# A change to a kernel

A Trainium2 kernel in raw Bass. Each change is traced through the code before it is run; then its result is given, and at the end why.

## The inputs

From the reference program:

~~~python
kernel_name = 'mk_gnn_preln_d4_gnn_r16_7fd9a1'
~~~

The reference program's inputs, by name, type and shape:

~~~text
x: float32 [6250, 256]
src: int32 [100000]
dst: int32 [100000]
edge_type_2: int32 [100000]
L0_gnn_W_in: float32 [256, 256]
L0_gnn_b_in: float32 [256]
L0_gnn_W_agg: float32 [3, 256, 256]
L0_gnn_W_self: float32 [3, 256, 256]
L0_gnn_b_hid: float32 [3, 256]
L0_gnn_W_out: float32 [256, 256]
L0_gnn_b_out: float32 [256]
L1_gnn_W: float32 [256, 256]
L1_gnn_att_src: float32 [8, 32]
L1_gnn_att_dst: float32 [8, 32]
L1_gnn_bias: float32 [256]
L1_gnn_gamma: float32 [256]
L1_gnn_beta: float32 [256]
L2_gnn_W0: float32 [256, 256]
L2_gnn_b0: float32 [256]
L2_gnn_g0: float32 [256]
L2_gnn_beta0: float32 [256]
L2_gnn_W1: float32 [256, 256]
L2_gnn_b1: float32 [256]
L2_gnn_g1: float32 [256]
L2_gnn_beta1: float32 [256]
L3_gnn_W_rel: float32 [2, 256, 256]
L3_gnn_b_rel: float32 [2, 256]
L3_gnn_W_ih: float32 [1024, 256]
L3_gnn_b_ih: float32 [1024]
L3_gnn_b_hh: float32 [1024]
L3_gnn_W1: float32 [128, 256]
L3_gnn_b1: float32 [128]
L3_gnn_W2: float32 [128, 128]
L3_gnn_b2: float32 [128]
L3_gnn_W3: float32 [256, 128]
L3_gnn_b3: float32 [256]
~~~

## The kernel

This version passes the check below. Parts that the changes do not touch are left out, as marked.

~~~python
from contextlib import ExitStack
import concourse.bass as bass
from concourse import mybir
F32 = mybir.dt.float32
I32 = mybir.dt.int32
I16 = mybir.dt.int16
BF16 = mybir.dt.bfloat16
ALU = mybir.AluOpType
ACT = mybir.ActivationFunctionType
AX = mybir.AxisListType.X
P = 128
LN_EPS = 1e-5
SLOPE = 0.2
def build(nc, io, out):
    N, D = io["x"].shape
    E = io["src"].shape[0]
    HEADS, DH = io["L1_gnn_att_src"].shape
    T = -(-N // P)
    NP = T * P
    C = -(-E // P)
    EP = C * P
    STEPS = C + T - 1
    U = 10
    HALF = U // 2
    TURNS = STEPS // U
    assert TURNS * U == STEPS
    SB = -(-(STEPS + HALF) // P)
    B = 7
    K = T // B
    assert K * B == T
    GW = D + HEADS
# ... lines 32 to 35 left out
    Q = D // P
    ctx = ExitStack()
    with ctx:
        def sb(name, shape, dt=F32):
            return ctx.enter_context(nc.sbuf_tensor(name, shape, dt))
        sems = {}
        def sem(name):
            if name not in sems:
                sems[name] = ctx.enter_context(nc.semaphore(name))
            return sems[name]
        def dram(name, shape, dt=F32):
            return nc.dram_tensor(name, shape, dt).ap()
# ... lines 48 to 66 stand in the diff
        onehot_t = sb("onehot_t", [P, HALF, P])
        hbuf = sb("hbuf", [P, B, D])
        hT = sb("hT", [P, B * Q, P])
        tbuf = sb("tbuf", [P, B, GW])
        xb = sb("xb", [P, B, D])
# ... lines 72 to 77 left out
        ident = sb("ident", [P, P])
# ... lines 79 to 85 stand in the diff
        rstd = sb("rstd", [P, B])
        nmr = sb("nmr", [P, B])
        a_own = sb("a_own", [P, T, HEADS])
        dst_tab = sb("dst_tab", [P, T, 2 * HEADS])
# ... lines 90 to 99 left out
        bn_sum = sb("bn_sum", [P, D])
        bn_a = sb("bn_a", [P, D])
# ... lines 102 to 114 stand in the diff
        key_tile = place(C, BF16)
        is_tile = place(C, I16)
        running = place(C)
        all_ones = place(C)
# ... lines 119 to 121 left out
        SLOTS = 17
# ... lines 123 to 133 left out
        chunk_row = place(C)[0:1, :]
# ... lines 135 to 140 stand in the diff
        psT = psum[:, 0:4, :].rearrange("p b (f c) -> p (b f) c", c=P)
        BANKS = 4
        GB = HALF
# ... lines 144 to 163 left out
        W, R, NLOADS = {}, {}, {}
        for ph, (ws, rs) in LOADS.items():
# ... lines 166 to 183 left out
        def row(ph, name, n=D):
            return pbuf[:, R[ph, name]:R[ph, name] + n]
        def over_batch(ap):
            return ap.unsqueeze(1).broadcast_to([P, B, ap.shape[1]])
        def heads(ap):
# ... lines 189 to 203 stand in the diff
        FREE = BANKS - 1
        def count(units, k, unit, items=1, j=None):
            before = 0
            for names in units.values():
                if unit in names:
                    at = before * K + names.index(unit)
                    return k * (len(names) * items) + (at * items + (items if j is None else j + 1))
                before += len(names)
        ORDER = [BY_DST if ph in ("l2", "s1") else BY_SRC for ph in PASSES]
        GAT = PASSES.index("l2")
        HALVES, FIRST, TAIL = STEPS // HALF, 2, 4
        GAT_TURNS = (HALVES - FIRST - TAIL) // 4
        assert FIRST + 4 * GAT_TURNS + TAIL == HALVES
        ONEHOTS = [g * (STEPS + HALF) - (HALF if g > GAT else 0) for g in range(len(PASSES))]
        def filled(g, h):
            n = -(-(HALVES - h) // 4)
            return (TURNS * (g - (g > GAT)) if h < 2 else 0) + (n if g > GAT else 0)
        def slot_sem(r, u):
            return sem(f"gathered{r * HALF + u}") if r < 2 else sem(f"gathered_half{r}")
        def gat_halves(eng, half, tiles=None):
            def run(n0, count, at):
# ... lines 225 to 235 stand in the diff
            step(K - 1, False)
        @block.sync
        def _(sp):
            def load_params(ph):
                ws, rs = LOADS[ph]
                done = sem(ph + "_params")
# ... lines 242 to 250 left out
            def rows(ap, k, first=0):
                return tiled(ap)[:, bass.ds(k * B + first, B), :]
# ... lines 253 to 260 left out
            sp.dma_start(res[N:NP, :], zrows[0:NP - N, :]).then_inc(sem("stored"), 16)
# ... lines 262 to 267 left out
            def step_tiles(o):
                sp.wait_ge(sem("tile_i"), o + 1)
# ... lines 270 to 276 stand in the diff
            sp.dma_start(xb[:], rows(res, 0)).then_inc(sem("in_x"), 16)
            step_tiles(BY_DST)
            def first(k, more):
                if more:
# ... lines 281 to 296 stand in the diff
            chunk_ends(BY_SRC)
            step_tiles(BY_SRC)
# ... lines 299 to 305 stand in the diff
                if more:
                    sp.wait_ge(sem("l2_rstored"), k * 16 + 16)
                    sp.dma_start(rb[:], rows(res, k + 1)).then_inc(sem("l2_r"), 16)
                sp.wait_ge(sem("taken_act"), count(TABLES, k, "l2_tab", B))
                sp.dma_start(rows(gat_table, k), tbuf[:]).then_inc(sem("stored"), 16)
# ... lines 311 to 318 left out
            def ga(k, more):
                sp.wait_ge(sem("ga_x2"), k * B + B)
                sp.dma_start(rows(res, k), xb[:]).then_inc(sem("ga_rstored"), 16)
# ... lines 322 to 328 stand in the diff
            sp.wait_ge(sem("mm"), U + STEPS * (GAT + 1))
            sp.dma_start(tbuf[:], rows(gat_table, 0)).then_inc(sem("ga_xh"), 16)
            sp.dma_start(rb[:], rows(res, 0)).then_inc(sem("ga_r"), 16)
# ... lines 332 to 343 left out
                    sp.dma_start(rows(rel_table, k, r * T), tbuf2 if r else tbuf[:, :, 0:D]).then_inc(sem("stored"), 16)
# ... lines 345 to 351 left out
            sp.wait_ge(sem("summed"), GB + len(PASSES) * STEPS)
# ... lines 353 to 370 left out
        def _(pool):
# ... lines 372 to 405 left out
            with pool.Fori(1, SORT_TURNS) as i:
# ... lines 407 to 417 stand in the diff
                        pool.reg_add(gat_puts[r], gat_puts[r], 1)
                        for u in range(HALF):
                            nc.gpsimd.indirect_dma_start(
                                out=gat_ring[r][:, u, :], out_offset=None, in_=gat_table,
                                in_offset=bass.IndirectOffsetOnAxis(ap=idx_slot[:, r * HALF + u:r * HALF + u + 1], axis=0)
# ... lines 423 to 429 stand in the diff
                        pool.reg_add(halves[h], halves[h], 1)
                        for u in range(h * HALF, (h + 1) * HALF):
                            nc.gpsimd.indirect_dma_start(
                                out=ring[:, u, 0:D], out_offset=None, in_=tab,
                                in_offset=bass.IndirectOffsetOnAxis(ap=idx_slot[:, u:u + 1], axis=0)).then_inc(sem(f"gathered{u}"), 16)
            pool.wait_ge(sem("idx_ready"), sum((pool.snap(r) for r in halves[1:] + gat_puts), pool.snap(halves[0])))
# ... lines 436 to 442 stand in the diff
                        pe.wait_ge(sem("taken_dve"), FREE + count(PRODUCTS, k, ready, B, j))
                    else:
                        pe.wait_ge(sem(ready), k * B + (j + 1))
                    pe.wait_ge(sem("acts_hT"), count(TRANSPOSED, k, unit, B, j))
                    for q in range(kt):
                        last = nc.tensor.transpose(psum[:, j % BANKS, q * P:(q + 1) * P], src[:, j, q * P:(q + 1) * P], ident[:])
                    last.then_inc(sem("acts_T"), 1)
                def product(j):
                    pe.wait_ge(sem("acts_hT"), FREE + count(TRANSPOSED, k, hT_of or unit, B, j))
                    pe.wait_ge(sem("taken_dve"), count(PRODUCTS, k, unit, B, j))
                    for q in range(kt):
                        last = nc.tensor.matmul(psum[:, 4 + j % BANKS, 0:n], hT[:, j * Q + q, :], w(q),
                                                start=(q == 0), stop=(q == kt - 1))
                    last.then_inc(sem("product"), 1)
                for j in range(B):
                    if not hT_of:
                        if j == 0:
                            transposed(0)
                        if j + 1 < B:
                            transposed(j + 1)
# ... lines 463 to 476 stand in the diff
                for b in range(2):
                    last = nc.tensor.matmul(psum[:, b, 0:HC], ones[0:1, :], bound_row[:, b * HC:(b + 1) * HC], start=True, stop=True)
# ... lines 479 to 483 left out
                        pe.wait_ge(sem("edge_T_read"), 2 * o + 1)
# ... lines 485 to 487 left out
                pe.wait_ge(sem("edge_T_read"), 2 * o + 2)
# ... lines 489 to 495 left out
            with pe.Fori(0, K) as k:
                unit(k, "in_u", cols(W["in", "W_in"], D), D, "in_h")
# ... lines 498 to 509 stand in the diff
                unit(k, "l2_u", cols(W["l2", "W_out"], D), D, "l2_h")
                unit(k, "l2_tab", cols(W["l2", "W_gat"], GW + HEADS), GW + HEADS, "l2_ln_h")
            pe.wait_ge(sem("amax"), 1)
            nc.tensor.transpose(psum[0:HEADS, 0, 0:P], amax[:], ident[:]).then_inc(sem("amax_T"), 1)
            pe.wait_ge(sem("gdiag"), 1)
# ... lines 515 to 530 stand in the diff
                    pass
                else:
# ... lines 533 to 539 stand in the diff
                ahead = not isinstance(n, int) or n + 2 < HALVES
# ... lines 541 to 544 left out
                    pe.wait_ge(sem("summed"), n * HALF + (STEPS * g + v + 1))
                    nc.tensor.matmul(psum[:, v, 0:GW], onehot[:, r * HALF + v, :], gat_ring[r][:, v, :],
                                     start=True, stop=True).then_inc(sem("mm"), 1)
                if ahead:
# ... lines 549 to 556 stand in the diff
                    for j in range(B):
# ... lines 558 to 566 left out
                pe.wait_ge(sem(ph + "_params"), 16 * NLOADS[ph])
# ... lines 568 to 586 left out
        def _(act):
            def take_T(k, unit, kt=Q, table=None, n=D, also=None):
                def rows(j):
                    if j == 0:
                        act.wait_ge(sem("stored"), k * 16 + 16 * STORED[table])
                    act.wait_ge(sem("product"), count(PRODUCTS, k, unit, B, j))
                    nc.scalar.copy(tbuf[:, j, 0:n], psum[:, 4 + j % BANKS, 0:n]).then_inc(sem("taken_act"), 1)
# ... lines 594 to 602 left out
            def take_tab(k, ph, n=D, also=None):
                take_T(k, ph + "_tab", Q, ph, n, also)
# ... lines 605 to 611 left out
            def on_tiles(k, ready, to, of, func, done, n=D, tiles=range(B)):
                for j in tiles:
                    if ready in PRODUCT_UNITS:
                        act.wait_ge(sem("taken_dve"), FREE + count(PRODUCTS, k, ready, B, j))
                    else:
                        act.wait_ge(sem(ready), k * B + (j + 1))
                    nc.scalar.activation(to[:, j, 0:n], of[:, j, 0:n], func).then_inc(sem(done), 1)
            def put_indices(i, h, g, idx):
# ... lines 620 to 629 stand in the diff
                    for f in range(0, SB, 4):
                        n = min(4, SB - f)
                        last = nc.scalar.copy(to[:, f * P:(f + n) * P], psT[:, f:f + n, :].rearrange("p f c -> p (f c)"))
                    last.then_inc(sem("edge_T_read"), 1)
            step_tables(BY_DST)
            with act.Fori(0, K) as k:
                ln_relu(k, "in", "in_h")
# ... lines 637 to 648 stand in the diff
                ln_relu(k, "l2", "l2_ln_h")
# ... lines 650 to 732 left out
                take_T(k, "fi_3", 1)
# ... lines 734 to 740 stand in the diff
            norms = {ph: dve.alloc_register("norms_" + ph) for names in NORMS.values() for ph in names}
# ... lines 742 to 746 left out
            def once(ins):
                once_n[0] += 1
                then(ins, "dve_once", once_n[0])
# ... lines 750 to 767 left out
            def take(k, unit, f, also=None):
                for j in range(B):
                    if unit.endswith("_tab"):
                        dve.wait_ge(sem("taken_act"), count(TABLES, k, unit, B, j))
                    else:
                        dve.wait_ge(sem("product"), count(PRODUCTS, k, unit, B, j))
                    f(j, psum[:, 4 + j % BANKS, :]).then_inc(sem("taken_dve"), 1)
                    if also:
                        also(j)
            def copied(to, of):
                return V.tensor_scalar(to, of, 1.0, None, op0=ALU.mult)
            def own_at(k, j):
                return own[:, bass.ds(k * B + j, 1), :].rearrange("p t c -> p (t c)")
            def mean_and_own(k, ph, tiles=range(B)):
                for j in tiles:
                    t = bass.ds(k * B + j, 1)
                    V.scalar_tensor_tensor(out=xb[:, j, :], in0=acc[:, t, 0:D].rearrange("p t c -> p (t c)"), scalar=rdeg[:, t],
                                           in1=own_at(k, j), op0=ALU.mult, op1=ALU.add).then_inc(sem(ph + "_pre"), 1)
            def make_onehot(g, step, u):
                V.tensor_scalar(onehot[:, u, :], iota_row[:], node_loc[:, ORDER[g], bass.ds(step, 1)], None,
                                op0=ALU.is_equal).then_inc(sem("onehot"), 1)
            def add_sums(step, g, bank, tile, w, wait=True):
# ... lines 790 to 821 stand in the diff
# ... lines 822 to 837 left out
            HC = C // 2
# ... lines 839 to 852 left out
            def step_tables(o):
# ... lines 854 to 858 left out
                for s in range(SB):
# ... lines 860 to 865 stand in the diff
                                     accum_out=counts[:, bass.ds(t, 1)]), "counts", t + 1)
# ... lines 867 to 877 left out
# ... lines 878 to 883 stand in the diff
                def f(k):
                    return lambda j, ps: V.tensor_tensor(own_at(k, j), ps[:, D:2 * D], row(ph, "b_hid"), ALU.add)
                return f
            dve.wait_ge(sem("in_params"), 16 * NLOADS["in"])
            with dve.Fori(0, K) as k:
# ... lines 889 to 891 left out
                take(k, "in_u", lambda j, ps: V.tensor_tensor(hbuf[:, j, :], ps[:, 0:D], row("in", "b_in"), ALU.add))
# ... lines 893 to 908 stand in the diff
                for q in range(Q):
                    n = a * Q + q
                    once(V.tensor_tensor(xb[:, n, :], wbuf[:, q, wg:wg + D], row("l2", name), ALU.mult))
# ... lines 912 to 914 left out
            def logits(k):
                def f(j, ps):
                    t = bass.ds(k * B + j, 1)
                    copied(a_own[:, t, :].rearrange("p t h -> p (t h)"), ps[:, D:GW])
                    return copied(dst_tab[:, t, 0:HEADS].rearrange("p t h -> p (t h)"), ps[:, GW:GW + HEADS])
                return f
            def l2(k, more):
                dve.wait_ge(sem("l2_r"), k * 16 + 16)
                then(V.tensor_tensor(rb[:], rb[:], over_batch(row("l2", "b_out")), ALU.add), "l2_rb", k + 1)
# ... lines 924 to 927 left out
                take(k, "l2_u", lambda j, ps: V.tensor_tensor(xb[:, j, :], ps[:, 0:D], rb[:, j, :], ALU.add), stats)
# ... lines 929 to 946 left out
            V.scalar_tensor_tensor(out=dmax, in0=dmax, scalar=SLOPE, in1=dmax, op0=ALU.mult, op1=ALU.max).then_inc(sem("dst_tab"), 1)
# ... lines 948 to 965 left out
            def gat_half(n, r, tiles):
# ... lines 967 to 977 left out
                if not isinstance(n, int) or n + 3 < HALVES:
# ... lines 979 to 992 stand in the diff
# ... lines 993 to 1009 left out
                V.tensor_tensor(acc[:, t, 0:D], xb[:], over_batch(row("ga", "bias")), ALU.add).then_inc(sem("bs_rows"), 1)
# ... lines 1011 to 1025 left out
            once(V.tensor_tensor(bn_a[:], bn_a[:], row("ga", "gamma"), ALU.mult))
            once(V.tensor_tensor(bn_b[:], bn_mean[:], bn_a[:], ALU.mult))
            once(V.tensor_tensor(bn_b[:], row("ga", "beta"), bn_b[:], ALU.subtract))
# ... lines 1029 to 1032 left out
                then(V.tensor_tensor(xb[:, j, :], xb[:, j, :], rb[:, j, :], ALU.add), "ga_x2", n)
# ... lines 1034 to 1054 left out
                dve.wait_ge(sem(ph + "_pre"), k * B + (j + 1))
# ... lines 1056 to 1085 left out
                    take(k, f"s1_u{r}", lambda j, ps: V.tensor_tensor(u[:, j, 0:D], ps[:, 0:D], row("s1", f"b{r}"), ALU.add),
                         None if not more else (lambda j: pre_stats(k + 1, "s1", j)) if r == 0 else (lambda j: ln_affine(k + 1, "s1", j)))
# ... lines 1088 to 1091 left out
                        dve.wait_ge(sem("stored"), k * 32 + 16 * STORED["s1"])
                    if more and r == 1:
                        dve.wait_ge(sem("s1_r"), k * 16 + 32)
                    take(k, f"s1_v{r}", lambda j, ps: V.tensor_tensor(v[:, j, 0:D], ps[:, 0:D], row("s1", f"b{r}"), ALU.add),
                         (lambda j: x3_stats(k + 1, j)) if more and r == 1 else None)
# ... lines 1097 to 1105 left out
            dve.wait_ge(sem("stored"), 16 * ALL_STORED["s1"])
# ... lines 1107 to 1155 left out
~~~

## The check

Each version is built for the chip and then run in the instruction-level simulator with its race detector on. The run must end, and the outputs must be finite and agree with the reference within bounds. A version can fail by a data race, a semaphore race, a deadlock, NaN or inf, wrong values, a read of memory that it has not written, or a refusal by the build. The simulator fills memory that was never written with NaN and refuses most reads of bytes that still belong to an earlier tile.

## Change 1, to the kernel above

~~~diff
--- before.py
+++ after.py
@@ -48,19 +48,22 @@
         BY_DST, BY_SRC = 0, 1
         recs = [dram("recs_by_dst", (C, P), I32), dram("recs_by_src", (C, P), I32)]
         tile_row_dram = dram("tile_row_dram", (2, SB, P), I16)
-        table = dram("table", (NP, D))
+        SPARE = T
+        tables = [dram(f"table{n}", (NP + P, D)) for n in range(2)]
         gat_table = dram("gat_table", (NP, GW))
         rel_table = dram("rel_table", (2 * NP, D))
         res = dram("res", (NP, D))
         def tiled(ap):
             return ap.rearrange("(t p) c -> p t c", p=P)
-        acc = sb("acc", [P, T, GW])
-        own = sb("own", [P, T, D])
+        acc = sb("acc", [P, T + 1, GW])
+        own = sb("own", [P, T + 2, D])
         idx_by_src = sb("idx_by_src", [P, SB * P], I16)
         idx_rel = sb("idx_rel", [P, SB * P], I16)
         idx_by_dst = sb("idx_by_dst", [P, SB * P], I16)
         node_loc = sb("node_loc", [P, 2, SB * P], BF16)
-        tile_row = sb("tile_row", [1, 2, SB * P], I16)
+        HB = 8
+        turn_row = sb("turn_row", [1, 2, TURNS * 2 * HB], I16)
+        left_row = sb("left_row", [1, 2, 2 * T], I16)
         ring = sb("ring", [P, U, GW])
         idx_slot = sb("idx_slot", [P, 2 * U], I32)
         onehot = sb("onehot", [P, 2 * U, P])
@@ -79,7 +82,7 @@
         ones = sb("ones", [P, P])
         ones_last = sb("ones_last", [P, P])
         part = sb("part", [P, 1])
-        rdeg = sb("rdeg", [P, T])
+        rdeg = sb("rdeg", [P, T + 1])
         st = sb("st", [P, B, 6])
         mv = sb("mv", [P, B, 2])
         sd = sb("sd", [P, B])
@@ -102,13 +105,14 @@
         bn_b = sb("bn_b", [P, D])
         bn_mean = sb("bn_mean", [P, D])
         carrier = sb("carrier", [P, 8])
+        act_carrier = sb("act_carrier", [P, 1])
         acc_flat = acc[:, :, :].rearrange("p t c -> p (t c)")
         at = [0]
         def place(n, dt=F32):
             words = n if dt in (F32, I32) else -(-n // 2)
             ap = acc_flat[:, at[0]:at[0] + words]
             at[0] += words
-            assert at[0] <= T * GW
+            assert at[0] <= (T + 1) * GW
             return ap if dt == F32 else ap.bitcast(dt)[:, 0:n]
         edges = place(3 * C, I32).rearrange("p (a c) -> p a c", a=3)
         rec_sb = [place(C, I32), place(C, I32)]
@@ -135,6 +139,8 @@
         step_no, chunk_f, chunk_c, tile_f, tile_base = (place(SB) for _ in range(5))
         chunk_i = place(SB, I32)
         tile_i = place(SB, I16)
+        tile_row = place(SB * P, I16)[0:1, :]
+        come, done, tiles_read, tiles_same = (place(TURNS + T + 1)[0:1, :] for _ in range(4))
         zrows = xb[:, 0, :]
         before = hbuf[:, 0, 0:P]
         psum = ctx.enter_context(nc.psum_tensor("psum", [P, 8, 512], F32))
@@ -189,15 +195,18 @@
             return ap.rearrange("p (h d) -> p h d", h=HEADS)
         block = ctx.enter_context(nc.Block())
         PASSES = ["in", "l0", "l1", "l2", "ga", "s0", "s1"]
-        STORES = [K] * (len(PASSES) - 1) + [2 * K]
+        SLOT_PHASES = ["l0", "l1"]
+        STORES = [0 if ph in SLOT_PHASES else K for ph in PASSES[:-1]] + [2 * K]
         STORED = {ph: 1 + sum(STORES[:g]) for g, ph in enumerate(PASSES)}
         ALL_STORED = {ph: STORED[ph] + n for ph, n in zip(PASSES, STORES)}
-        ACC_READ = {ph: (ph + "_pre", T) for ph in PASSES} | {"ga": ("ga_x2", T)}
-        TRANSPOSED = {"in": ["in_u", "in_tab"], "l0": ["l0_tab"], "l1": ["l1_tab"], "l2": ["l2_u", "l2_tab"],
+        ACC_READ = {ph: (ph + "_pre", T) for ph in PASSES if ph not in SLOT_PHASES} | {"ga": ("ga_x2", T)}
+        ZEROED = [g for g, ph in enumerate(PASSES) if ph not in SLOT_PHASES]
+        TABLE_OF = [tables[n] for n in (0, 1, 0, 0, 0, 1, 0)]
+        TRANSPOSED = {"in": ["in_u", "in_tab"], "l2": ["l2_u", "l2_tab"],
                       "ga": ["ga_tab"], "s0": ["s0_tab"], "s1": ["s1_u0", "s1_v0", "s1_v1"],
                       "fi": ["fi_i", "fi_1", "fi_2", "fi_3"]}
         PRODUCTS = TRANSPOSED | {"s1": ["s1_u0", "s1_u1", "s1_v0", "s1_v1"], "fi": ["fi_i", "fi_g", "fi_o", "fi_1", "fi_2", "fi_3"]}
-        TABLES = {ph: [ph + "_tab"] for ph in PASSES if ph != "s1"}
+        TABLES = {ph: [ph + "_tab"] for ph in PASSES if ph != "s1" and ph not in SLOT_PHASES}
         NORMS = {"in": ["in"], "l2": ["l2"], "ga": ["ga"], "s0": ["s0"], "s1": ["s1", "s1b"]}
         LN_BIASED = {"in": ["in"], "l2": ["l2"], "ga": ["ga"], "s1": ["s1b"]}
         PRODUCT_UNITS = [u for names in PRODUCTS.values() for u in names]
@@ -225,11 +234,32 @@
                 got = tiles(n0, count) if tiles else None
                 for m in range(count):
                     n = n0 + m
-                    half(n, (at + m) % 4, *([got[m * HALF:(m + 1) * HALF]] if tiles else []))
+                    half(n, (at + m) % 4, *([got[m]] if tiles else []))
             run(0, FIRST, 0)
             with eng.Fori(0, GAT_TURNS) as i:
                 run(i * 4 + FIRST, 4, FIRST)
             run(HALVES - TAIL, TAIL, HALVES - TAIL)
+        TAIL = 3
+        BY_TURNS = T - TAIL
+        NS = TURNS + BY_TURNS + TAIL
+        SLOT_T = {"l0": ["tab"], "l1": ["tab"]}
+        SLOT_P = {"l0": ["tab"], "l1": ["tab"]}
+        BANK_T, BANK_P = 5, 6
+        def slot_count(units, ph, n, unit=None):
+            names = units[ph] if units else [None]
+            before = sum(len(units[p]) if units else 1 for p in SLOT_PHASES[:SLOT_PHASES.index(ph)]) * NS
+            return n * len(names) + (before + names.index(unit) + 1)
+        def more_slots(eng, reg, o, slot, skip, regs=None):
+            eng.load([reg], left_row[0:1, o, 2 * T - 1:2 * T])
+            with eng.If(eng.snap(reg) < BY_TURNS):
+                with eng.Fori(0, BY_TURNS) as m:
+                    if regs:
+                        eng.load(regs, left_row[0:1, o, bass.ds(m * 2, 2)])
+                    slot(m + TURNS, *([eng.snap(r, min_val=0, max_val=SPARE + n) for n, r in enumerate(regs)] if regs else [None, None]))
+            with eng.Else():
+                skip()
+            for j in range(TAIL):
+                slot(TURNS + BY_TURNS + j, BY_TURNS + j, BY_TURNS + j)
         def batches(eng, step):
             with eng.Fori(0, K - 1) as k:
                 step(k, True)
@@ -270,7 +300,7 @@
                 for s in range(SB):
                     sp.dma_start(tile_row_dram[o, s:s + 1, :].rearrange("o p -> p o"), tile_i[:, s:s + 1]).then_inc(sem("tile_out"), 16)
                 sp.wait_ge(sem("tile_out"), 16 * SB * (o + 1))
-                sp.dma_start(tile_row[0:1, o, :], tile_row_dram[o].rearrange("s p -> (s p)").unsqueeze(0)).then_inc(sem("tile_row"), 16)
+                sp.dma_start(tile_row, tile_row_dram[o].rearrange("s p -> (s p)").unsqueeze(0)).then_inc(sem("tile_row"), 16)
             chunk_ends(BY_DST)
             sp.wait_ge(sem("x_copied"), 16)
             sp.wait_ge(sem("stored"), 16)
@@ -281,16 +311,37 @@
                     sp.wait_ge(sem("in_h"), k * B + B)
                     sp.dma_start(xb[:], rows(res, k + 1)).then_inc(sem("in_x"), 16)
                 sp.wait_ge(sem("taken_act"), count(TABLES, k, "in_tab", B))
-                sp.dma_start(rows(table, k), tbuf[:, :, 0:D]).then_inc(sem("stored"), 16)
+                sp.dma_start(rows(tables[0], k), tbuf[:, :, 0:D]).then_inc(sem("stored"), 16)
             def table_out(ph):
                 def step(k, more):
                     sp.wait_ge(sem("taken_act"), count(TABLES, k, ph + "_tab", B))
-                    sp.dma_start(rows(table, k), tbuf[:, :, 0:D]).then_inc(sem("stored"), 16)
+                    sp.dma_start(rows(TABLE_OF[PASSES.index(ph)], k), tbuf[:, :, 0:D]).then_inc(sem("stored"), 16)
                 return step
             def settled(ph):
+                if ph in SLOT_PHASES:
+                    sp.wait_ge(sem("slot_taken"), 1 + slot_count(SLOT_P, ph, NS - 1, SLOT_P[ph][-1]))
+                    return
                 sp.wait_ge(sem("stored"), 16 * ALL_STORED[ph])
                 if ph != "s1":
                     sp.wait_ge(sem("taken_dve"), FREE + count(PRODUCTS, K - 1, ph + "_tab", B))
+            slot_regs = [sp.alloc_register(f"sp_slot{n}") for n in range(2)]
+            def slots_out(ph):
+                g, s = PASSES.index(ph) - 1, SLOT_PHASES.index(ph)
+                def out(n, tile, stored, at):
+                    sp.wait_ge(sem("slot_rows"), slot_count(None, ph, n))
+                    sp.dma_start(tiled(TABLE_OF[g + 1])[:, bass.ds(tile, 1), :], tbuf[:, 0:1, 0:D]).then_inc(sem(stored), 16)
+                    sp.wait_ge(sem(stored), at)
+                    sp.sem_inc(sem("slot_out"), 1)
+                sp.wait_ge(sem("turn_row"), ORDER[g] + 1)
+                with sp.Fori(0, TURNS) as i:
+                    sp.load(slot_regs[0:1], turn_row[0:1, ORDER[g], bass.ds(i * (2 * HB) + HALF, 1)])
+                    out(i, sp.snap(slot_regs[0], min_val=0, max_val=SPARE), "slot_stored", i * 16 + 16 * ((TURNS + TAIL) * s + 1))
+                def slot(n, tile, _):
+                    if isinstance(n, int):
+                        out(n, tile, "slot_stored", 16 * ((TURNS + TAIL) * s + n - BY_TURNS + 1))
+                    else:
+                        out(n, tile, "left_stored", n * 16 + 16 * (BY_TURNS * s + 1 - TURNS))
+                more_slots(sp, slot_regs[0], ORDER[g], slot, lambda: sp.sem_inc(sem("slot_out"), BY_TURNS), slot_regs)
             batches(sp, first)
             for h in range(2):
                 sp.wait_ge(sem(f"scattered{h}"), 16 * SLOTS * SORT_TURNS)
@@ -299,7 +350,7 @@
             for prev, ph in (("in", "l0"), ("l0", "l1")):
                 settled(prev)
                 load_params(ph)
-                batches(sp, table_out(ph))
+                slots_out(ph)
             def l2(k, more):
                 sp.wait_ge(sem("l2_res"), k + 1)
                 sp.dma_start(rows(res, k), rb[:]).then_inc(sem("l2_rstored"), 16)
@@ -322,7 +373,7 @@
                 if more:
                     sp.dma_start(rb[:], rows(res, k + 1)).then_inc(sem("ga_r"), 16)
                 sp.wait_ge(sem("taken_act"), count(TABLES, k, "ga_tab", B))
-                sp.dma_start(rows(table, k), tbuf[:, :, 0:D]).then_inc(sem("stored"), 16)
+                sp.dma_start(rows(tables[0], k), tbuf[:, :, 0:D]).then_inc(sem("stored"), 16)
             settled("l2")
             sp.wait_ge(sem("l2_rstored"), 16 * K)
             load_params("ga")
@@ -407,11 +458,17 @@
                 scatter(i, False)
             step_edges(BY_SRC)
             for g, ph in enumerate(PASSES):
-                pool.wait_ge(*((sem(ACC_READ[ph][0]), ACC_READ[ph][1]) if g > 0 else (sem("edge_T_read"), 4)))
                 if g == 0:
-                    pool.wait_ge(sem("tile_out"), 16 * SB * 2)
-                nc.gpsimd.memset(acc[:], 0.0).then_inc(sem("acc_zero"), 1)
-                pool.wait_ge(sem("stored"), 16 * ALL_STORED[ph])
+                    pool.wait_ge(sem("edge_T_read"), 4)
+                    pool.wait_ge(sem("turn_row"), 2)
+                elif g in ZEROED:
+                    pool.wait_ge(sem(ACC_READ[ph][0]), ACC_READ[ph][1])
+                if g in ZEROED:
+                    nc.gpsimd.memset(acc[:], 0.0).then_inc(sem("acc_zero"), 1)
+                if ph in SLOT_PHASES:
+                    pool.wait_ge(sem("slot_out"), 1 + slot_count(None, ph, NS - 1))
+                else:
+                    pool.wait_ge(sem("stored"), 16 * ALL_STORED[ph])
                 if g == GAT:
                     def gather(n, r):
                         pool.wait_ge(sem("idx_ready"), n + (HALVES * g + 1))
@@ -423,7 +480,7 @@
                             ).then_inc(slot_sem(r, u), 16)
                     gat_halves(pool, gather)
                     continue
-                tab = rel_table if ph == "s1" else table
+                tab = rel_table if ph == "s1" else TABLE_OF[g][0:NP, :]
                 with pool.Fori(0, TURNS) as i:
                     for h in range(2):
                         pool.wait_ge(sem("idx_ready"), i * 2 + (HALVES * g + h + 1))
@@ -436,7 +493,7 @@
             pool.wait_ge(sem("sort_slots"), pool.snap(sorts[0]) + pool.snap(sorts[1]))
         @block.tensor
         def _(pe):
-            regs = [pe.alloc_register(f"pe_tile{u}") for u in range(4 * HALF)]
+            regs = [pe.alloc_register(f"pe_tile{u}") for u in range(4 * HB)]
             def unit(k, unit, w, n, ready=None, src=hbuf, kt=Q, hT_of=None):
                 def transposed(j):
                     if ready in PRODUCT_UNITS:
@@ -463,14 +520,44 @@
                     product(j)
             def cols(at, n):
                 return lambda q: wbuf[:, q, at:at + n]
-            def edge_pass(g, w):
+            def slot_T(ph, unit, ready, src, kt=Q):
+                def f(n, *_):
+                    pe.wait_ge(sem(ready), slot_count(None, ph, n))
+                    pe.wait_ge(sem("slot_hT"), slot_count(SLOT_T, ph, n, unit))
+                    for q in range(kt):
+                        last = nc.tensor.transpose(psum[:, BANK_T, q * P:(q + 1) * P], src[:, q * P:(q + 1) * P], ident[:])
+                    last.then_inc(sem("slot_T"), 1)
+                return f
+            def slot_P(ph, unit, w, cols_n, kt=Q, hT_of=None):
+                def f(n, *_):
+                    pe.wait_ge(sem("slot_hT"), 1 + slot_count(SLOT_T, ph, n, hT_of or unit))
+                    pe.wait_ge(sem("slot_taken"), slot_count(SLOT_P, ph, n, unit))
+                    for q in range(kt):
+                        last = nc.tensor.matmul(psum[:, BANK_P, 0:cols_n], hT[:, q, :], w(q), start=(q == 0), stop=(q == kt - 1))
+                    last.then_inc(sem("slot_P"), 1)
+                return f
+            def edge_pass(g, w, ph=None, slot={}):
+                if ph:
+                    pe.wait_ge(sem(ph + "_params"), 16 * NLOADS[ph])
+                    pe.wait_ge(sem("turn_row"), ORDER[g] + 1)
                 with pe.Fori(0, TURNS) as i:
                     for u in range(U):
+                        if u in slot:
+                            slot[u](i)
                         pe.wait_ge(sem(f"gathered{u}"), i * 16 + 16 * (filled(g, u // HALF) + 1))
                         pe.wait_ge(sem("onehot"), i * U + (ONEHOTS[g] + u + 1))
                         pe.wait_ge(sem("summed"), i * U + (STEPS * g + u + 1))
                         nc.tensor.matmul(psum[:, u % GB, 0:w], onehot[:, u, :], ring[:, u, 0:w],
                                          start=True, stop=True).then_inc(sem("mm"), 1)
+                if ph:
+                    def skip():
+                        for name, units in (("slot_T", SLOT_T), ("slot_P", SLOT_P)):
+                            nc.tensor.matmul(psum[:, BANK_T, 0:1], ident[:], ident[:, 0:1], start=True,
+                                             stop=True).then_inc(sem(name), BY_TURNS * len(units[ph]))
+                    def all_of(n, *tiles):
+                        for u in sorted(slot):
+                            slot[u](n, *tiles)
+                    more_slots(pe, regs[0], ORDER[g], all_of, skip)
             HC = C // 2
             def chunk_bounds(o):
                 pe.wait_ge(sem("bound_row"), o + 1)
@@ -498,12 +585,10 @@
                 unit(k, "in_tab", cols(W["in", "agg"], 2 * D), 2 * D, "in_u")
             chunk_bounds(BY_SRC)
             step_tables(BY_SRC)
-            edge_pass(0, D + 1)
-            for g, ph in ((1, "l0"), (2, "l1")):
-                pe.wait_ge(sem(ph + "_params"), 16 * NLOADS[ph])
-                with pe.Fori(0, K) as k:
-                    unit(k, ph + "_tab", cols(W[ph, "agg"], 2 * D), 2 * D, ph + "_h")
-                edge_pass(g, D)
+            for g, (w, ph) in enumerate(((D + 1, "l0"), (D, "l1"))):
+                edge_pass(g, w, ph, {2: slot_T(ph, "tab", "slot_h", hbuf[:, 0, :]),
+                                     4: slot_P(ph, "tab", cols(W[ph, "agg"], 2 * D), 2 * D)})
+            edge_pass(2, D)
             pe.wait_ge(sem("l2_params"), 16 * NLOADS["l2"])
             pe.wait_ge(sem("w_att"), 2 * Q)
             with pe.Fori(0, K) as k:
@@ -515,16 +600,14 @@
             nc.tensor.matmul(psum[:, 1, 0:HEADS], ones[0:HEADS, :], gdiag[:], start=True, stop=True).then_inc(sem("gmax_mm"), 1)
             g = GAT
             pe.wait_ge(sem("dst_tab"), 1)
-            pe.wait_ge(sem("tile_row"), 32)
             def onehots_T(n, r):
                 pe.wait_ge(sem("onehot"), n * HALF + (ONEHOTS[g] + HALF))
                 for v in range(HALF):
                     last = nc.tensor.transpose(ps_oh[:, v, :], onehot[:, r * HALF + v, :], ident[:])
                 last.then_inc(sem("oh_T"), 1)
             def step_tiles(n, count):
-                some = regs[0:count * HALF]
-                nc.tensor.load(some, tile_row[0:1, BY_DST, bass.ds(n * HALF, count * HALF)])
-                return some
+                nc.tensor.load(regs[0:count * HB], turn_row[0:1, BY_DST, bass.ds(n * HB, count * HB)])
+                return [regs[m * HB:m * HB + HALF] for m in range(count)]
             def logits(n, tiles):
                 pe.wait_ge(sem("oh_t"), n + 1)
                 if isinstance(n, int) and n == 0:
@@ -533,7 +616,7 @@
                     pe.wait_ge(sem("z_less"), n)
                 for v in range(HALF):
                     last = nc.tensor.matmul(ps_log[:, v, :], onehot_t[:, v, :],
-                                            dst_tab[:, bass.ds(nc.tensor.snap(tiles[v]), 1), :].rearrange("p t h -> p (t h)"),
+                                            dst_tab[:, bass.ds(nc.tensor.snap(tiles[v], min_val=0, max_val=T - 1), 1), :].rearrange("p t h -> p (t h)"),
                                             start=True, stop=True)
                 last.then_inc(sem("log_mm"), 1)
             def gat_half(n, r, tiles):
@@ -549,8 +632,9 @@
                     logits(n + 2, tiles)
             for n in range(2):
                 onehots_T(n, n)
-                logits(n, step_tiles(n, 1))
-            gat_halves(pe, gat_half, lambda n, count: step_tiles(n + 2, count))
+                logits(n, step_tiles(n, 1)[0])
+            gat_halves(pe, gat_half, lambda n, count: step_tiles(n + 2, count) if not isinstance(n, int) or n + 2 + count <= HALVES else
+                       step_tiles(n + 2, count - 2) + [None] * 2)
             for bank, (name, items, at) in enumerate((("bs", 1, lambda t, j: acc[:, bass.ds(t, 1), 0:D].rearrange("p t c -> p (t c)")),
                                                       ("bv", B, lambda t, j: hbuf[:, j, :]))):
                 def sums(k):
@@ -620,10 +704,39 @@
                 act.wait_ge(sem("mm"), i * U + (STEPS * g + (h + 1) * HALF))
                 nc.scalar.copy(idx_slot[:, h * HALF:(h + 1) * HALF],
                                idx[:, bass.ds(i * U + h * HALF, HALF)]).then_inc(sem("idx_ready"), 1)
-            def edge_pass(g, idx):
+            def slot_take_T(ph, unit, kt=Q):
+                def f(n, *_):
+                    act.wait_ge(sem("slot_T"), slot_count(SLOT_T, ph, n, unit))
+                    nc.scalar.copy(hT[:, 0:kt, :].rearrange("p q c -> p (q c)"), psum[:, BANK_T, 0:kt * P]).then_inc(sem("slot_hT"), 1)
+                return f
+            def slot_act(ph, ready, to, of, func, done):
+                def f(n, *_):
+                    act.wait_ge(sem(ready), slot_count(None, ph, n))
+                    nc.scalar.activation(to, of, func).then_inc(sem(done), 1)
+                return f
+            def slot_table(ph, unit, w=D):
+                def f(n, *_):
+                    act.wait_ge(sem("slot_out"), slot_count(None, ph, n))
+                    act.wait_ge(sem("slot_P"), slot_count(SLOT_P, ph, n, unit))
+                    nc.scalar.copy(tbuf[:, 0, 0:w], psum[:, BANK_P, 0:w]).then_inc(sem("slot_rows"), 1)
+                return f
+            left = act.alloc_register("act_left")
+            def edge_pass(g, idx, ph=None, slot=(), sems=()):
+                if ph:
+                    act.wait_ge(sem("turn_row"), ORDER[g] + 1)
                 with act.Fori(0, TURNS) as i:
                     for h in range(2):
                         put_indices(i, h, g, idx)
+                    for f in slot:
+                        f(i)
+                if ph:
+                    def skip():
+                        for name, times in sems:
+                            nc.scalar.copy(act_carrier[:], part[:]).then_inc(sem(name), BY_TURNS * times)
+                    def all_of(n, *tiles):
+                        for f in slot:
+                            f(n, *tiles)
+                    more_slots(act, left, ORDER[g], all_of, skip)
             def step_tables(o):
                 for a, to in enumerate((idx_by_src if o == BY_SRC else idx_rel, node_loc[:, o, :])):
                     act.wait_ge(sem("edge_T"), 2 * o + a + 1)
@@ -637,12 +750,11 @@
                 take_T(k, "in_u")
                 take_tab(k, "in")
             step_tables(BY_SRC)
-            edge_pass(0, idx_by_src)
-            for g, ph in ((1, "l0"), (2, "l1")):
-                relu = lambda k, tiles=range(B): on_tiles(k, ph + "_pre", hbuf, xb, ACT.Relu, ph + "_h", tiles=tiles)
-                relu(0)
-                batches(act, lambda k, more: take_tab(k, ph, also=(lambda j: relu(k + 1, [j])) if more else None))
-                edge_pass(g, idx_by_src)
+            for g, ph in enumerate(("l0", "l1")):
+                edge_pass(g, idx_by_src, ph, (slot_act(ph, "slot_pre", hbuf[:, 0, :], xb[:, 0, :], ACT.Relu, "slot_h"),
+                                              slot_take_T(ph, "tab"), slot_table(ph, "tab")),
+                          (("slot_h", 1), ("slot_hT", 1), ("slot_rows", 1)))
+            edge_pass(2, idx_by_src)
             relu = lambda k, tiles=range(B): on_tiles(k, "l2_pre", hbuf, xb, ACT.Relu, "l2_h", tiles=tiles)
             def l2(k, more):
                 take_T(k, "l2_u")
@@ -734,7 +846,7 @@
         @block.vector
         def _(dve):
             V = nc.vector
-            regs = [dve.alloc_register(f"dve_tile{u}") for u in range(4 * HALF)]
+            regs = [dve.alloc_register(f"dve_tile{u}") for u in range(4 * HB)]
             def then(ins, name, value=1):
                 ins.then_inc(sem(name), 1)
                 dve.wait_ge(sem(name), value)
@@ -790,32 +902,78 @@
                 if wait:
                     dve.wait_ge(sem("mm"), step + (U + STEPS * g + 1))
                 dve.wait_ge(sem("summed"), step + (GB + STEPS * g))
-                a = acc[:, bass.ds(V.snap(tile), 1), 0:w].rearrange("p t c -> p (t c)")
+                a = acc[:, bass.ds(V.snap(tile, min_val=0, max_val=T - 1), 1), 0:w].rearrange("p t c -> p (t c)")
                 V.tensor_tensor(a, a, psum[:, bank, 0:w], ALU.add).then_inc(sem("summed"), 1)
             def norms_done(g):
                 for ph in NORMS.get(PASSES[g], ()):
                     dve.wait_ge(sem("ln_mv"), V.snap(norms[ph]))
                     n = list(norms).index(ph)
                     V.memset(carrier[:, n:n + 1], 0.0)
-            def step_tiles(o, step, count):
-                some = regs[0:count]
-                V.load(some, tile_row[0:1, o, bass.ds(step, count)])
-                return some
-            def edge_pass(g, w):
+            def step_tiles(o, n, count):
+                V.load(regs[0:count * HB], turn_row[0:1, o, bass.ds(n * HB, count * HB)])
+                return [regs[m * HB:m * HB + HALF] for m in range(count)], regs[HALF:HALF + 2]
+            def tile_of(buf, t):
+                return buf[:, bass.ds(t, 1), :].rearrange("p t c -> p (t c)")
+            def slot_pre(ph, g, degrees=False):
+                def f(n, r, w):
+                    loop = not isinstance(n, int) and n is not None
+                    dve.wait_ge(sem("summed"), summed_at[0])
+                    if degrees:
+                        then(V.tensor_scalar(rdeg[:, bass.ds(r, 1)], acc[:, bass.ds(r, 1), D], 1.0, None, op0=ALU.max), "deg", n + 1)
+                        then(V.reciprocal(rdeg[:, bass.ds(r, 1)], rdeg[:, bass.ds(r, 1)]), "rdeg", n + 1)
+                    V.scalar_tensor_tensor(out=xb[:, 0, :], in0=tile_of(acc, r)[:, 0:D], scalar=rdeg[:, bass.ds(r, 1)],
+                                           in1=tile_of(own, r), op0=ALU.mult, op1=ALU.add).then_inc(sem("slot_pre"), 1)
+                return f
+            def slot_zero(ph):
+                def f(n, r, w):
+                    dve.wait_ge(sem("slot_pre"), slot_count(None, ph, n))
+                    a = tile_of(acc.bitcast(I32), r)
+                    V.tensor_scalar(a, a, 0, None, op0=ALU.bitwise_and).then_inc(sem("slot_zero"), 1)
+                return f
+            def slot_own(ph, unit, at, b):
+                def f(n, r, w):
+                    dve.wait_ge(sem("slot_rows"), slot_count(None, ph, n))
+                    V.tensor_tensor(tile_of(own, w), psum[:, BANK_P, at:at + D], b, ALU.add).then_inc(sem("slot_taken"), 1)
+                return f
+            summed_at = [None]
+            def edge_pass(g, w, ph=None, slot={}, sems=()):
                 norms_done(g)
                 for u in range(HALF):
                     make_onehot(g, u, u)
-                dve.wait_ge(sem("acc_zero"), g + 1)
+                if g in ZEROED:
+                    dve.wait_ge(sem("acc_zero"), ZEROED.index(g) + 1)
+                else:
+                    last = PASSES[g]
+                    dve.wait_ge(sem("slot_zero"), slot_count(None, last, NS - 1))
+                    dve.wait_ge(sem("slot_taken"), 1 + slot_count(SLOT_P, last, NS - 1, SLOT_P[last][-1]))
+                if ph:
+                    dve.wait_ge(sem(ph + "_params"), 16 * NLOADS[ph])
                 with dve.Fori(0, TURNS) as i:
-                    tiles = step_tiles(ORDER[g], i * U, U)
+                    tiles, (r, w_to) = step_tiles(ORDER[g], i * 2, 2)
+                    tiles = tiles[0] + tiles[1]
                     for u in range(U):
+                        if u in slot:
+                            summed_at[0] = i * U + (GB + STEPS * g + u)
+                            slot[u](i, V.snap(r, min_val=0, max_val=SPARE), V.snap(w_to, min_val=0, max_val=SPARE + 1))
                         make_onehot(g, i * U + (u + HALF), (u + HALF) % U)
                         add_sums(i * U + u, g, u % GB, tiles[u], w)
                 dve.wait_ge(sem("summed"), GB + STEPS * (g + 1))
+                if ph:
+                    summed_at[0] = GB + STEPS * (g + 1)
+                    def skip():
+                        for name, times in sems:
+                            V.memset(carrier[:], 0.0).then_inc(sem(name), BY_TURNS * times)
+                    def all_of(n, *tiles):
+                        for u in sorted(slot):
+                            slot[u](n, *tiles)
+                    more_slots(V, regs[0], ORDER[g], all_of, skip, regs[1:3])
             V.memset(edges[:, 0:2, :], NP - 1)
             V.memset(edges[:, 2, :], 0)
             V.memset(zrows, 0.0).then_inc(sem("pads_set"), 1)
             V.memset(all_ones, 1.0).then_inc(sem("acts_hT"), FREE)
+            V.memset(carrier[:, 0:1], 0.0).then_inc(sem("slot_hT"), 1)
+            V.memset(carrier[:, 1:2], 0.0).then_inc(sem("slot_taken"), 1)
+            V.memset(carrier[:, 2:3], 0.0).then_inc(sem("slot_out"), 1)
             V.memset(position, 0.0).then_inc(sem("taken_dve"), FREE)
             V.memset(ones[:], 1.0).then_inc(sem("mm"), U)
             V.memset(ring[:, :, D:D + 1], 1.0).then_inc(sem("summed"), GB)
@@ -860,6 +1018,29 @@
                     last = V.tensor_scalar(edge_f[:, 1, s, :], edge_i[:, s, :], tile_base[:, s:s + 1], None, op0=ALU.subtract)
                 last.then_inc(sem("edge_f"), 1)
                 dve.wait_ge(sem("edge_T_read"), 2 * o + 2)
+            def turn_tables(o):
+                dve.wait_ge(sem("tile_row"), 16 * (o + 1))
+                halves_of = turn_row[0:1, o, :].rearrange("p (h e) -> p h e", e=HB)
+                once(V.tensor_copy(halves_of[:, :, 0:HALF], tile_row[:, 0:STEPS].rearrange("p (h e) -> p h e", e=HALF)))
+                n = TURNS + BY_TURNS
+                come_t, done_t = come[:, 0:n], done[:, 0:n + 1]
+                once(V.memset(come_t, float(BY_TURNS)))
+                once(V.memset(done_t, 0.0))
+                once(V.tensor_scalar(come_t[:, 0:TURNS], tile_row[:, 0:STEPS].rearrange("p (t u) -> p t u", u=U)[:, :, 0],
+                                     float(BY_TURNS), None, op0=ALU.min))
+                once(V.tensor_tensor_scan(done_t[:, 1:n + 1], all_ones[0:1, 0:n], come_t, 0.0, op0=ALU.add, op1=ALU.min))
+                same, read = tiles_same[:, 0:n], tiles_read[:, 0:n]
+                once(V.tensor_tensor(same, done_t[:, 0:n], done_t[:, 1:n + 1], ALU.is_equal))
+                once(V.tensor_scalar(read, done_t[:, 0:n], -1.0, float(SPARE), op0=ALU.mult, op1=ALU.add))
+                once(V.tensor_tensor(read, read, same, ALU.mult))
+                once(V.tensor_tensor(read, read, done_t[:, 0:n], ALU.add))
+                once(V.tensor_tensor(same, same, read, ALU.add))
+                left_of = left_row[0:1, o, 0:2 * BY_TURNS].rearrange("p (m e) -> p m e", e=2)
+                for e, tiles in enumerate((read, same)):
+                    once(V.tensor_copy(turn_row[0:1, o, :].rearrange("p (t e) -> p t e", e=2 * HB)[:, :, HALF + e], tiles[:, 0:TURNS]))
+                    once(V.tensor_copy(left_of[:, :, e], tiles[:, TURNS:n]))
+                V.tensor_copy(left_row[0:1, o, 2 * T - 1:2 * T], done_t[:, TURNS:TURNS + 1]).then_inc(sem("turn_row"), 1)
+                dve.wait_ge(sem("turn_row"), o + 1)
             step_chunks(BY_DST)
             with dve.Fori(0, T) as t:
                 then(V.tensor_scalar(is_tile, key_tile, iota_row[:, bass.ds(t, 1)], 0.0, op0=ALU.is_equal, op1=ALU.add,
@@ -878,6 +1059,7 @@
             dve.wait_ge(sem("position"), V.snap(sort_tiles))
             V.tensor_scalar(pos_i, position, -1.0, None, op0=ALU.add).then_inc(sem("positions"), 1)
             step_tables(BY_DST)
+            turn_tables(BY_DST)
             once(V.tensor_scalar(idx_by_dst[:], idx_rel[:], float(NP), float(-NP), op0=ALU.is_ge, op1=ALU.mult))
             once(V.tensor_tensor(idx_by_dst[:], idx_by_dst[:], idx_rel[:], ALU.add))
             def own_hid(ph):
@@ -893,16 +1075,13 @@
                 take(k, "in_tab", own_hid("in")(k))
             step_chunks(BY_SRC)
             step_tables(BY_SRC)
-            dve.wait_ge(sem("tile_row"), 32)
-            edge_pass(0, D + 1)
-            once(V.tensor_scalar(rdeg[:], acc[:, :, D], 1.0, None, op0=ALU.max))
-            once(V.reciprocal(rdeg[:], rdeg[:]))
-            for g, ph in ((1, "l0"), (2, "l1")):
-                dve.wait_ge(sem(ph + "_params"), 16 * NLOADS[ph])
-                mean_and_own(0, ph)
-                batches(dve, lambda k, more: take(k, ph + "_tab", own_hid(ph)(k),
-                                                  (lambda j: mean_and_own(k + 1, ph, [j])) if more else None))
-                edge_pass(g, D)
+            turn_tables(BY_SRC)
+            once(V.memset(own[:, T:T + 2, :], 0.0))
+            for g, ph in enumerate(("l0", "l1")):
+                edge_pass(g, D + 1 if g == 0 else D, ph,
+                          {0: slot_pre(ph, g, g == 0), 2: slot_zero(ph), 7: slot_own(ph, "tab", D, row(ph, "b_hid"))},
+                          (("slot_pre", 1), ("slot_zero", 1), ("slot_taken", 1)) + ((("deg", 1), ("rdeg", 1)) if g == 0 else ()))
+            edge_pass(2, D)
             dve.wait_ge(sem("l2_params"), 16 * NLOADS["l2"])
             wg = W["l2", "W_gat"]
             for a, name in enumerate(("att_src", "att_dst")):
@@ -979,14 +1158,14 @@
                     gat_onehots(n + 3, (r + 3) % 4)
             for n in range(3):
                 gat_onehots(n, n)
-            dve.wait_ge(sem("acc_zero"), g + 1)
+            dve.wait_ge(sem("acc_zero"), ZEROED.index(g) + 1)
             gat_logits(0, 0)
             def last_tiles(n, count):
                 if isinstance(n, int) and n == 0:
-                    return [None] * HALF + step_tiles(BY_DST, 0, (count - 1) * HALF)
-                return step_tiles(BY_DST, (n - 1) * HALF, count * HALF)
+                    return [None] + step_tiles(BY_DST, 0, count - 1)[0]
+                return step_tiles(BY_DST, n - 1, count)[0]
             gat_halves(dve, gat_half, last_tiles)
-            for v, tile in enumerate(step_tiles(BY_DST, (HALVES - 1) * HALF, HALF)):
+            for v, tile in enumerate(step_tiles(BY_DST, HALVES - 1, 1)[0][0]):
                 add_sums((HALVES - 1) * HALF + v, g, v, tile, GW)
             dve.wait_ge(sem("summed"), GB + STEPS * (g + 1))
             once(V.tensor_tensor(w_self[:], a_own[:], dlog, ALU.add))
~~~

### Trace

1. The hunks in order:
   - Buffers: `table` becomes `tables[0..1]` with NP+P rows. `acc` gets T+1 tiles, `own` T+2 and `rdeg` T+1. SBUF `turn_row` and `left_row` appear, and `tile_row` moves into `acc` scratch next to `come, done, tiles_read, tiles_same`. `act_carrier` is added.
   - Bookkeeping: `SLOT_PHASES`, `ZEROED`, `TABLE_OF`; l0 and l1 leave the batch counters.
   - `gat_halves` passes `got[m]`. After it come `TAIL = 3`, `BY_TURNS`, `NS`, banks 5 and 6, `slot_count` and `more_slots`.
   - SP: `slots_out` with `slot_stored`, `left_stored`, `slot_out`.
   - Pool: acc memset and table waits change.
   - PE: `slot_T`, `slot_P`, and tile loads with stride HB.
   - ACT: slot functions, `skip`.
   - DVE: `slot_pre`, `slot_zero`, `slot_own`, `turn_tables`; the GAT tile loads are re-indexed.

2. Tables: can a pass read a table that is being rewritten? `TABLE_OF` is tables 0,1,0,0,0,1,0. Pass 0 gathers from tables[0] while l0 slots write `TABLE_OF[1]` = tables[1]. Pass 1 gathers from tables[1] while l1 writes tables[0]. Pool starts pass 1 at `slot_out` ≥ 1+NS and pass 2 at 1+2·NS, and SP increments only after `sp.wait_ge(sem(stored), at)`. This closes.

3. The schedule table. `come` for turn t is the tile at step 10t, capped at BY_TURNS, and `done[n+1] = min(done[n]+1, come[n])`. A turn that advances reads tile done[n] < come[n], which is complete. An idle turn has same=1, so read = T and write = T+1. The added tiles of `acc`, `own` and `rdeg` and the extra table rows cover those. Both spare `own` tiles are set by `once(V.memset(own[:, T:T + 2, :], 0.0))`, and spare `acc` by Pool's memset. Indices are in range.

4. Does the slot chain stall? For turn 0 of pass 0:
   - DVE at u=0 does `slot_pre`.
   - ACT, past `put_indices(0, …)`, makes `slot_h`.
   - PE at u=2 waits `slot_h` ≥ 1 and `slot_hT` ≥ 1, the latter from DVE's carrier memset, then transposes into bank 5.
   - ACT raises `slot_hT` to 2. PE at u=4 waits 2 and `slot_taken` ≥ 1, then writes bank 6.
   - ACT waits `slot_out` ≥ 1 and copies; DVE at u=7 waits `slot_rows` ≥ 1.

   By then DVE has needed mm only through u=6, and PE can issue those. A middle turn shifts each number by i. The chain flows.

5. Banks. The Trainium skill's PSUM page makes two engines in one bank and quadrant at once an error. Edge sums use banks 0..4 (`u % GB`), slots 5 and 6. In bank 6, ACT reads, then DVE after `slot_rows`, then PE after `slot_taken`. In bank 5, PE's `skip` matmul follows the last turn's `slot_P`, which waited for ACT's read through `slot_hT`. The earlier `in_tab` products are released by l0_params, which SP loads after `settled("in")`. No collision is seen.

6. `skip` counts: each semaphore gets BY_TURNS, so tail slots n = TURNS+BY_TURNS+j see their numbers. `slot_stored` in the tail is 16·((TURNS+3)·s + TURNS + j + 1), which matches. Passes 0 and 1 both use BY_SRC, so their branches agree. The first writer of `part`, read by ACT's `skip`, is not printed.

7. `turn_row`: entries 0..4 of each half and 5, 6 of each even half are written. The loads take all eight, so entry 7 and entries 13..15 of each pair enter registers without a writer. Those registers are never snapped: `[m * HB:m * HB + HALF]` and `regs[HALF:HALF + 2]` leave them out. Whether the load itself is refused is not settled by these lines; it stays a possible fault.

8. The name `TAIL`. The untouched lines set `HALVES, FIRST, TAIL = STEPS // HALF, 2, 4`, compute `GAT_TURNS = (HALVES - FIRST - TAIL) // 4` and assert the sum. `gat_halves` ends with `run(HALVES - TAIL, TAIL, HALVES - TAIL)`. The change then writes `TAIL = 3` at the same indentation, in the same function `build`. Which value does `gat_halves` use? It is a nested function, so it reads the enclosing variable when called, and the calls stand in the engine blocks below. It sees 3, while GAT_TURNS and the assertion were evaluated with 4.

9. Trips by hand, H = HALVES. The first run gives n = 0, 1. The loop gives n = 2 up to 2+4·GAT_TURNS−1 = H−5. The last run is now `run(H-3, 3, H-3)`: n = H−3, H−2, H−1. Half H−4 is never visited by any engine that calls `gat_halves`; Pool, PE and DVE visibly do. For H = 14: halves 0,1, then 2..9, then 11,12,13; half 10 is missing. PE's tile list does not stop the build: n+2+3 = H+2 > H, so one loaded list plus two `None`, three entries for three halves, and only H−3 satisfies `ahead`.

10. Consequence on PE and DVE. PE at n = H−3, v = 0 waits `summed` ≥ (H−3)·5 + STEPS·g + 1. The initial count is GB = 5, so this needs the first sum of half H−4. DVE forms sums of half n−1 one half later, as `last_tiles` shows with `step_tiles(BY_DST, n - 1, count)`. The sum for H−4 waits on `mm` for the matmuls of half H−4. PE stopped at half H−5, so mm is at most U + STEPS·g + (H−4)·5. PE waits for a sum that needs a matmul PE has skipped. Could another increment fill the gap? `mm` in this pass comes from that matmul line, and `summed` from `add_sums`; the printed lines have no other source. The hidden waits in `gat_half` can only stall sooner. Even past this, DVE's `summed` ≥ GB + STEPS·(g+1) would stay five short.

11. Weighing. Passes 0 to 2 with their slots hold up on the printed lines. The unwritten `turn_row` padding is a possible earlier complaint, and `part` rests on unseen lines. The missing GAT half is certain on every schedule: the reassigned `TAIL` should leave the GAT pass waiting for ever. The forecast is a deadlock.

Verdict before the run: it deadlocks (chance of passing: 4 in 100).

### Result

The version read memory that it had not written, or went out of bounds.

~~~text
RuntimeError: Attempt to read data for sbuf tensor turn_row (id: 12) accessed memory that's partially uninitialized
~~~

## Trying a fix

Step 7 found this fault: the partially uninitialized `turn_row` is its unwritten entry 7 and entries 13 to 15. A memset in `turn_tables` must precede every entry write, covering both loaders. Step 8's `TAIL` clash, a separate fault, is mended by renaming the slot constant.

~~~diff
--- before.py
+++ after.py
@@ -240,7 +240,7 @@
                 run(i * 4 + FIRST, 4, FIRST)
             run(HALVES - TAIL, TAIL, HALVES - TAIL)
-        TAIL = 3
-        BY_TURNS = T - TAIL
-        NS = TURNS + BY_TURNS + TAIL
+        SLOT_TAIL = 3
+        BY_TURNS = T - SLOT_TAIL
+        NS = TURNS + BY_TURNS + SLOT_TAIL
         SLOT_T = {"l0": ["tab"], "l1": ["tab"]}
         SLOT_P = {"l0": ["tab"], "l1": ["tab"]}
@@ -259,5 +259,5 @@
             with eng.Else():
                 skip()
-            for j in range(TAIL):
+            for j in range(SLOT_TAIL):
                 slot(TURNS + BY_TURNS + j, BY_TURNS + j, BY_TURNS + j)
         def batches(eng, step):
@@ -336,8 +336,8 @@
                 with sp.Fori(0, TURNS) as i:
                     sp.load(slot_regs[0:1], turn_row[0:1, ORDER[g], bass.ds(i * (2 * HB) + HALF, 1)])
-                    out(i, sp.snap(slot_regs[0], min_val=0, max_val=SPARE), "slot_stored", i * 16 + 16 * ((TURNS + TAIL) * s + 1))
+                    out(i, sp.snap(slot_regs[0], min_val=0, max_val=SPARE), "slot_stored", i * 16 + 16 * ((TURNS + SLOT_TAIL) * s + 1))
                 def slot(n, tile, _):
                     if isinstance(n, int):
-                        out(n, tile, "slot_stored", 16 * ((TURNS + TAIL) * s + n - BY_TURNS + 1))
+                        out(n, tile, "slot_stored", 16 * ((TURNS + SLOT_TAIL) * s + n - BY_TURNS + 1))
                     else:
                         out(n, tile, "left_stored", n * 16 + 16 * (BY_TURNS * s + 1 - TURNS))
@@ -1021,4 +1021,5 @@
             def turn_tables(o):
                 dve.wait_ge(sem("tile_row"), 16 * (o + 1))
+                once(V.memset(turn_row[0:1, o, :], 0))
                 halves_of = turn_row[0:1, o, :].rearrange("p (h e) -> p h e", e=HB)
                 once(V.tensor_copy(halves_of[:, :, 0:HALF], tile_row[:, 0:STEPS].rearrange("p (h e) -> p h e", e=HALF)))
~~~

Every entry of a row of `turn_row` is now written before a load can reach it, since `once` waits for the memset and `turn_row` is signalled later. `gat_halves` sees 4 again, so half H−4 is visited. No SBUF is added; `dve_once` only counts two more. The remaining risk is a fault hidden so far: the unseen first writer of `part`, or an ordering in the slot chain that the detector refuses. The patch is more likely than not to pass. Chance of passing: 66 in 100.

The patched version failed with a data race.

~~~text
RaceCondition: Single-core race (core 0)
WRITE(act_carrier) without proper synchronization with prior op WRITE(act_carrier) which is Activation instruction #627, but this WRITE is only synchronized with Activation instructions through #625.
Prior Instruction I-4547 : ACT TensorCopy out=[dt.float32@act_carrier_set:[[1, 128], [1, 1]]] in=[dt.float32@part_set:[[1, 128], [1, 1]]]  update:S[slot_h]+=46
Current Instruction I-4548 : ACT TensorCopy out=[dt.float32@act_carrier_set:[[1, 128], [1, 1]]] in=[dt.float32@part_set:[[1, 128], [1, 1]]]  update:S[slot_hT]+=46
~~~

### A second try, on top of the first

The first fault is gone: the run passes the loads of `turn_row` and reaches `skip`, where a second one that it hid now shows. The message names two ACT copies, I-4547 (`slot_h`+=46) and I-4548 (`slot_hT`+=46). Both write all of `act_carrier`; the second knows ACT's work only through #625, while the first is #627. `nc.scalar.copy(act_carrier[:], part[:])` repeats in `for name, times in sems` with no wait, and program order on one engine does not count as completion. The copies only carry increments, so each needs a column of its own. DVE's `V.memset(carrier[:], 0.0)` repeats in the same way, up to five times, and fits the eight columns. PE's two skip matmuls share column 0 of `BANK_T`, which the tail's transposes also rewrite; they get the bank's last two columns.

~~~diff
--- before.py
+++ after.py
@@ -106,5 +106,5 @@
         bn_mean = sb("bn_mean", [P, D])
         carrier = sb("carrier", [P, 8])
-        act_carrier = sb("act_carrier", [P, 1])
+        act_carrier = sb("act_carrier", [P, 3])
         acc_flat = acc[:, :, :].rearrange("p t c -> p (t c)")
         at = [0]
@@ -552,6 +552,6 @@
                 if ph:
                     def skip():
-                        for name, units in (("slot_T", SLOT_T), ("slot_P", SLOT_P)):
-                            nc.tensor.matmul(psum[:, BANK_T, 0:1], ident[:], ident[:, 0:1], start=True,
+                        for c, (name, units) in enumerate((("slot_T", SLOT_T), ("slot_P", SLOT_P))):
+                            nc.tensor.matmul(psum[:, BANK_T, 510 + c:511 + c], ident[:], ident[:, 0:1], start=True,
                                              stop=True).then_inc(sem(name), BY_TURNS * len(units[ph]))
                     def all_of(n, *tiles):
@@ -732,6 +732,6 @@
                 if ph:
                     def skip():
-                        for name, times in sems:
-                            nc.scalar.copy(act_carrier[:], part[:]).then_inc(sem(name), BY_TURNS * times)
+                        for c, (name, times) in enumerate(sems):
+                            nc.scalar.copy(act_carrier[:, c:c + 1], part[:]).then_inc(sem(name), BY_TURNS * times)
                     def all_of(n, *tiles):
                         for f in slot:
@@ -962,6 +962,6 @@
                     summed_at[0] = GB + STEPS * (g + 1)
                     def skip():
-                        for name, times in sems:
-                            V.memset(carrier[:], 0.0).then_inc(sem(name), BY_TURNS * times)
+                        for c, (name, times) in enumerate(sems):
+                            V.memset(carrier[:, c:c + 1], 0.0).then_inc(sem(name), BY_TURNS * times)
                     def all_of(n, *tiles):
                         for u in sorted(slot):
~~~

Within one `skip` no two carriers share bytes any more, and every semaphore still receives its 46 per unit. The next pass reuses the columns only after waits on later work of the same engine: `slot_T` for ACT, `summed` for DVE. `act_carrier` grows by two words a partition, and the slot transposes write only Q·P = D = 256 columns of their bank, so they stay below column 510. A further race in the tail slots or the GAT pass may still be hidden; passing is somewhat more likely than not. Chance of passing: 66 in 100.

The patched version passed the check.

The passing run shows that the patched version survives the check; it was not run on a chip. Zeroing `turn_row` and splitting the carriers only quiet the check: the printed lines use neither the padding nor the carriers' values. Restoring 4 for `gat_halves` removes the hang read from the printed waits, though no run tested it alone. The columns for DVE and PE are unproven: no message names them. In the second try `slot_T` is not ACT's own work: PE raises it after waits on ACT's `slot_h` and `slot_hT`, and through these it covers ACT's earlier copies. No overlap or part of the change is given up.

## Why change 1 failed

The check decides the load: a register load fails if any of its bytes was never written, even if its value is never used. Before the change, `tile_row` was filled whole by a DMA, so it had no unwritten entries. By the printed code this read would not harm a chip: `[m * HB:m * HB + HALF]` and `regs[HALF:HALF + 2]` leave the padded registers out.

The second run shows another rule, from the race detector: two ACT writes of the same SBUF bytes need between them a wait that covers the first write's completion, or an explicit drain, even though one engine makes both and nothing uses the value. This does not hold for every engine: the matmuls over `q` in `product` write one PSUM range with no wait between them. Before the change there was no `skip` and no `act_carrier`, and `norms_done` gave each norm a column of its own in `carrier`.

The separate `TAIL` clash would matter on a chip (not run). A nested function reads an enclosing variable when it is called, so `gat_halves` needs the value with which `GAT_TURNS` was computed. Before the change `TAIL` had one assignment.

The trace in hindsight. Step 7 found the right bytes, entry 7 and entries 13 to 15, and then wrote "Whether the load itself is refused is not settled by these lines". The stated check settled it: a load of memory that the version has not written fails. Step 11 then ranked this certain read, which comes in pass 0, below a hang in the GAT pass, which comes later.

Step 11 also wrote that passes 0 to 2 "hold up on the printed lines". The race on `act_carrier` refutes that: step 6 counted what `skip` adds to each semaphore and looked at its source `part`, but not at the destination that each copy rewrites.

The reassigned `TAIL` in steps 8 and 9 is a sound reading, but the hang was not run: the patched version renames the slot constant. The circular wait of step 10 agrees with the printed waits, but it does not say which sums are lost. DVE sums half n−1, so skipping visit H−4 drops the sums of half H−5, not only a matmul of H−4. At H−3 the `summed` wait of `add_sums` could not be met either: through half H−6 the count is 5·(H−5)+5 above the pass base, and the first sum of H−4 asks for 5·(H−4)+5.

To carry over. When a table gets padded rows, compare the entries its writers fill with the full width of every register load; under this check unwritten padding fails at the first load even if those registers are never used, and it outranks any fault that the run reaches only in a later pass. Look also at the destination of an instruction that only carries an increment: repeated on the same SBUF bytes without a wait, it can race with itself.
